# A change to a kernel

A Trainium2 kernel in raw Bass. Each change is traced through the code before it is run; then its result is given, and at the end why.

## The inputs

From the reference program:

~~~python
kernel_name = 'mk_dlrm_tower_d1_rec_r8_24e716'
~~~

The reference program's inputs, by name, type and shape:

~~~text
r_dense_features: float32 [512, 128]
ids: int32 [512, 26]
tbl_0: float32 [12500, 128]
tbl_1: float32 [1250, 128]
tbl_2: float32 [1250, 128]
tbl_3: float32 [1000, 128]
tbl_4: float32 [12500, 128]
tbl_5: float32 [125000, 128]
tbl_6: float32 [1250, 128]
tbl_7: float32 [12500, 128]
tbl_8: float32 [1250, 128]
tbl_9: float32 [1000, 128]
tbl_10: float32 [1000, 128]
tbl_11: float32 [1250, 128]
tbl_12: float32 [12500, 128]
tbl_13: float32 [12500, 128]
tbl_14: float32 [1250, 128]
tbl_15: float32 [1000, 128]
tbl_16: float32 [1000, 128]
tbl_17: float32 [1000, 128]
tbl_18: float32 [1250, 128]
tbl_19: float32 [12500, 128]
tbl_20: float32 [1250, 128]
tbl_21: float32 [1000, 128]
tbl_22: float32 [12500, 128]
tbl_23: float32 [12500, 128]
tbl_24: float32 [1000, 128]
tbl_25: float32 [1000, 128]
W_top1: float32 [607, 512]
b_top1: float32 [512]
W_top2: float32 [512, 256]
b_top2: float32 [256]
W_top3: float32 [256, 1]
~~~

## The kernel

This version passes the check below. Lines that stand in the diff are not repeated here, as marked.

~~~python
from contextlib import ExitStack
import concourse.bass as bass
from concourse import mybir
F32 = mybir.dt.float32
F32R = mybir.dt.float32r
# ... lines 6 to 30 stand in the diff
        for word in line.split():
            kind, what = word[0], word[1:]
            what, _, tile = what.partition(":")
# ... lines 34 to 53 stand in the diff
    UG = 16
    GT = 2
    UB = GB * UG
    NU = P // UB
# ... lines 58 to 92 stand in the diff
            k, top = KF, 4 * KF + 1
            if r == 0:
                yield k, k + 1, at + top, NF - top, KF - 1, at
                yield k + 1, k + 2, at + top + 4, NF - top - 4, KF - 2, at
            else:
                yield k, k + 2, at + top, NF - top, KF - 2, at
            if 4 * (KF + 2) + r < NCOL:
                yield k + 2, k + 3, at + top + 8, NF - top - 8, KF - 3, at
    def fold_to(i):
        for k0, k1, src, _, to, at in folds():
            if k0 <= i // 4 < k1 and src // 32 == i % 4:
# ... lines 104 to 140 stand in the diff
        def sem(name):
            return ctx.enter_context(nc.semaphore(name))
        ids_i = sb("ids_i", [P, T, NF - 1], I32)
# ... lines 144 to 156 stand in the diff
        b_2 = sb("b_2", [P, N2 // P])
        zeros = sb("zeros", [P, 1])
        ident = sb("ident", [P, P])
        ident_r = sb("ident_r", [NF - 1, NF - 1], F32R)
        row_i = sb("row_i", [P, R8], I32)
# ... lines 162 to 181 stand in the diff
        w_x_in = sem("w_x_in")
        w_2_in = sem("w_2_in")
        small_in = sem("small_in")
        rows_in = [[sem(f"rows_in{t}_{g}") for g in range(NG)] for t in range(T)]
        y_out = sem("y_out")
        zeros_ready = sem("zeros_ready")
        w_pair_zeroed = sem("w_pair_zeroed")
        ident_zeroed = sem("ident_zeroed")
        ident_ready = sem("ident_ready")
        row_i_ready = sem("row_i_ready")
        row_no_ready = sem("row_no_ready")
        pads_ready = sem("pads_ready")
        ids_f_ready = sem("ids_f_ready")
# ... lines 195 to 202 stand in the diff
        away_ready = sem("away_ready")
        hot_act = sem("hot_act")
        hot_used = sem("hot_used")
        group_ps = sem("group_ps")
        stored_dve = sem("stored_dve")
        stored_act = sem("stored_act")
# ... lines 209 to 217 stand in the diff
        h2_act = sem("h2_act")
        h2_dve = sem("h2_dve")
        y_ps = sem("y_ps")
        y_ready = sem("y_ready")
        def wait_stored(eng, s):
# ... lines 223 to 241 stand in the diff
        def h2_ps(m):
            return ps[:, H + m, BK - N2:BK - N2 + P]
        Y_PS = ps[:, H, BK - P:BK]
        def block_ps(c):
            return ps[:, H + c % 2, c // 2 * P:(c // 2 + 1) * P]
# ... lines 247 to 253 stand in the diff
        block = ctx.enter_context(nc.Block())
        @block.sync
        def _(sp):
            sp.dma_start(ids_i[:], ids.rearrange("(p t) f -> p t f", p=P)).then_inc(ids_in, 16)
# ... lines 258 to 301 stand in the diff
        @block.gpsimd
        def _(pool):
            nc.gpsimd.memset(ident[:], 0.0).then_inc(ident_zeroed, 1)
            nc.gpsimd.iota(row_i[:], pattern=[[1, R8]], base=0, channel_multiplier=R8).then_inc(row_i_ready, 1)
            pool.wait_ge(ident_zeroed, 1)
            nc.gpsimd.affine_select(out=ident[:], in_=ident[:], compare_op=ALU.not_equal, fill=1.0, base=0,
# ... lines 308 to 324 stand in the diff
        def _(act):
# ... lines 326 to 375 stand in the diff
                        nc.scalar.copy(dst, src)
                    nc.scalar.copy(*copies[-1]).then_inc(stored_act, 1)
                elif s[0] == "gram":
                    _, t, u = s
# ... lines 380 to 398 stand in the diff
                        act.wait_ge(l2_ps, 2 * (t - 1))
                    act.wait_ge(l1_ps, t * NB + c + 1)
                    nc.scalar.activation(h1_t[:, t % 2, c], block_ps(c), ACT.Relu).then_inc(h1_ready, 1)
                elif s[0] == "end":
                    t = s[1]
                    if t == 0:
                        act.wait_ge(small_in, 32)
                    act.wait_ge(l2_ps, 2 * t + 1)
                    if t >= 1:
                        act.wait_ge(y_ps, t)
                    nc.scalar.activation(h2_t[:, 0], h2_ps(0), ACT.Relu, bias=b_2[:, 0:1]).then_inc(h2_act, 1)
                elif s[0] == "y":
                    t = s[1]
                    act.wait_ge(y_ps, t + 1)
                    nc.scalar.copy(y[:, :, t], Y_PS[0:1]).then_inc(y_ready, 1)
# ... lines 414 to 420 stand in the diff
            nc.vector.tensor_copy(ident_r[:], ident[0:NF - 1, 0:NF - 1])
            dve.wait_ge(row_i_ready, 1)
# ... lines 423 to 457 stand in the diff
                    for dst, src in copies[:-1]:
                        nc.vector.tensor_copy(dst, src)
# ... lines 460 to 495 stand in the diff
                        dve.wait_ge(small_in, 32)
                    dve.wait_ge(l2_ps, 2 * t + 2)
                    if t >= 1:
                        dve.wait_ge(y_ps, t)
                    nc.vector.tensor_scalar(h2_t[:, 1], h2_ps(1), b_2[:, 1:2], 0.0, ALU.add, ALU.max).then_inc(h2_dve, 1)
        @block.tensor
        def _(pe):
# ... lines 503 to 521 stand in the diff
                    wait_stored(pe, banked[k - 2])
            def x_part(t, c):
                if t * NB + c >= 2:
# ... lines 525 to 560 stand in the diff
                    _, t, u = s
# ... lines 562 to 572 stand in the diff
                    for g in range(UG):
                        bank, col = GRAM + 2 * (u % 2) + g // BG, g % BG * GC
                        for q in range(0, GB, GT):
                            b0 = u * UB + g * GB + q
                            last = nc.tensor.matmul(ps[32 * q:32 * (q + GT), bank, col:col + GC],
# ... lines 578 to 596 stand in the diff
                    x_part(t, 0)
                elif s[0] == "l1":
                    _, t, c = s
                    cols = slice(c * P, (c + 1) * P)
                    if c >= 2:
                        x_part(t, c)
                    elif c == 0 and t < ND:
# ... lines 604 to 614 stand in the diff
                    t = s[1]
                    if t == 0:
                        pe.wait_ge(w_2_in, 16)
                    for m in range(N2 // P):
                        for c in range(NB):
                            if m == 0:
                                pe.wait_ge(h1_ready, t * NB + max(c + 1, NB - 1))
                            last = nc.tensor.matmul(h2_ps(m), w_2[:, c, m * P:(m + 1) * P], h1_t[:, t % 2, c],
                                                    start=c == 0, stop=c == NB - 1)
                        last.then_inc(l2_ps, 1)
                elif s[0] == "y":
                    t = s[1]
                    if t == 0:
                        pe.wait_ge(small_in, 32)
                    pe.wait_ge(h2_act, t + 1)
                    nc.tensor.matmul(Y_PS, w_3[:, 0:1].to_broadcast([P, P]), h2_t[:, 0], start=True, stop=False)
                    pe.wait_ge(h2_dve, t + 1)
                    nc.tensor.matmul(Y_PS, w_3[:, 1:2].to_broadcast([P, P]), h2_t[:, 1], start=False, stop=True).then_inc(y_ps, 1)
def kernel(**inputs):
    import numpy as _np
    import concourse.bacc as _bacc
    from concourse import mybir as _mybir
    from concourse.bass_utils import run_bass_kernel_spmd as _run
    nc = _bacc.Bacc("TRN2", target_bir_lowering=False, num_devices=1)
    arrays, aps = {}, {}
    tables = [f"tbl_{n}" for n in range(26)]
    for name in ["r_dense_features", "ids", *tables, "W_top1", "b_top1", "W_top2", "b_top2", "W_top3"]:
        a = _np.ascontiguousarray(inputs[name])
        arrays[f"in_{name}_dram"] = a
        aps[name] = nc.dram_tensor(f"in_{name}_dram", a.shape, _mybir.dt.from_np(a.dtype), kind="ExternalInput").ap()
    out = nc.dram_tensor("out_dram", (inputs["r_dense_features"].shape[0], 1), F32, kind="ExternalOutput").ap()
    dlrm_tower(nc, aps["r_dense_features"], aps["ids"], [aps[n] for n in tables], aps["W_top1"], aps["b_top1"],
               aps["W_top2"], aps["b_top2"], aps["W_top3"], out)
    r = _run(nc, [arrays], core_ids=[0])
    return r.results[0]["out_dram"]
~~~

## The check

Each version is built for the chip and then run in the instruction-level simulator with its race detector on. The run must end, and the outputs must be finite and agree with the reference within bounds. A version can fail by a data race, a semaphore race, a deadlock, NaN or inf, wrong values, a read of memory that it has not written, or a refusal by the build. The simulator fills memory that was never written with NaN and refuses most reads of bytes that still belong to an earlier tile.

## Change 1, to the kernel above

~~~diff
--- before.py
+++ after.py
@@ -6,25 +6,19 @@
 I32 = mybir.dt.int32
 ALU = mybir.AluOpType
 ACT = mybir.ActivationFunctionType
-AX = mybir.AxisListType
 P = 128
 SLOTS = 32
-ONEHOT = [10, 11, 16, 17, 18, 4]
-DOTS_FROM = 20
-GROUPS = [[[(0, 4)], [(19, 4)], [(23, 4)], [(4, 4)], [(12, 4)], [(8, 2)]],
-          [[(0, 4)], [(19, 4)], [(23, 4)], [(5, 3)], [(12, 4)], [(8, 2)]]]
+ONEHOT = [4, 10, 11, 16, 17, 18, 22, 25, 26]
+GROUPS = [[(0, 4)], [(12, 4)], [(5, 4)], [(9, 1), (19, 3)], [(23, 2)]]
 def features(group):
     return [f + k for f, n in group for k in range(n)]
 ORDER = [
-    "h h g0 h g1 h g2 h g3-5",
-    "u0 h u1 g0 h g1 h g2 h g3 h g4-5",
-    "u0-1 g0 h x0 l0:0 l1:0 g1 l2:0 l3:0 g2 e0 g3 d0-2:2 y0 x1 l0:1 l1:1 g4 d3-5:2 l2:1 g5 l3:1 e1",
-    "u0-1 y1 p2 d0-5:3 g0 x2 l0:2 g1 l1:2 g2 l2:2 g3 l3:2 e2 g4 y2 g5",
-    "u0-1 p3 x3 l0-3:3 e3 y3",
+    "h h g0 h g1 h g2 h g3 h g4 h h h",
+    "u0 g0 u1 g1 g2 g3 g4",
+    "u0-1 g0 x0 l0:0 l1:0 g1 l2:0 l3:0 g2 e0 g3 y0 x1 l0:1 l1:1 g4 l2:1 l3:1 e1",
+    "u0-1 y1 g0 x2 l0:2 g1 l1:2 g2 l2:2 g3 l3:2 e2 g4 y2",
+    "u0-1 x3 l0-3:3 e3 y3",
 ]
-def half_of(m):
-    n0 = len(ONEHOT) - 1
-    return (0, m) if m < n0 else (1, m - n0)
 def plan_steps():
     steps, hots = [], 0
     for t, line in enumerate(ORDER, -1):
@@ -34,20 +28,17 @@
             first, _, last = what.partition("-")
             for n in range(int(first or 0), int(last or first or 0) + 1):
                 if kind == "h":
-                    steps.append(("hot", *half_of(hots)))
+                    steps.append(("hot", 0, hots))
                     hots += 1
                 else:
-                    steps.append({"g": ("group", t + 1, n), "u": ("gram", t, n),
-                                  "l": ("l1", int(tile or 0), n), "e": ("end", n), "y": ("y", n),
-                                  "d": ("dot", int(tile or 0), n), "p": ("pairs", n), "x": ("x", n)}[kind])
+                    steps.append({"g": ("group", t + 1, n), "u": ("gram", t, n), "l": ("l1", int(tile or 0), n),
+                                  "e": ("end", n), "y": ("y", n), "x": ("x", n)}[kind])
     return steps
 def dlrm_tower(nc, dense, ids, tables, w1, b1, w2, b2, w3, out):
     B, D = dense.shape
     NF = len(tables) + 1
     N1, N2 = w2.shape
     T = B // P
-    HT = T // 2
-    HB = HT * P
     NCOL = NF - 1
     NQ = (NCOL + 3) // 4
     GB = 4
@@ -58,35 +49,38 @@
     GC = GT * NCOL
     BK = 512
     BG = UG // 2
-    assert BG * GC <= BK
-    NOHS = (len(ONEHOT) - 1, len(ONEHOT))
+    assert BG * GC <= BK and B == BK
+    NH = len(ONEHOT)
     R8 = 8
     RP = tables[ONEHOT[0] - 1].shape[0] // R8
-    NG = len(GROUPS[0])
+    NG = len(GROUPS)
     NPAIR = NF * (NF - 1) // 2
-    ACT_ONLY = 1
     ND = 2
-    ACT_CHUNKS = (2, 4, 7)
-    OHB = 16
+    ACT_CHUNKS = (3, 6)
+    DVE_CHUNKS = tuple(c for c in range(R8) if c not in ACT_CHUNKS)
+    OHB = 10
     RAW = 2
-    gathered = [f for g in GROUPS[0] for f in features(g) if f]
-    assert D == P and N1 == BK and sorted(gathered + ONEHOT[:-1]) == list(range(1, NF))
+    SPLIT = 2
+    gathered = [f for g in GROUPS for f in features(g) if f]
+    assert D == P and N1 == BK and sorted(gathered + ONEHOT) == list(range(1, NF))
     assert all(tables[f - 1].shape[0] == R8 * RP for f in ONEHOT) and w1.shape[0] == 2 * D + NPAIR
-    assert {f for g in GROUPS[1] for f in features(g) if f} == set(gathered) - set(ONEHOT)
     steps = plan_steps()
-    banked = [s for s in steps if s[0] in ("hot", "group", "pairs")]
+    banked = [s for s in steps if s[0] in ("hot", "group")]
     def bank_of(s):
         return banked.index(s) % 2
     def stored_by_act(s):
-        return s[0] != "group" or s[1] >= 1 or s[2] not in (0, 2)
+        return s[0] == "hot" or s[2] in ((1, 3, 4) if s[1] == 0 else (0, 2, 4))
     def stored_count(s):
         return sum(stored_by_act(b) == stored_by_act(s) for b in banked[:banked.index(s) + 1])
     def pair_row(i):
         return D + i * NF - i * (i + 1) // 2
     NB = N1 // P
-    SPREAD = tables[ONEHOT[0] - 1].shape[0] // R8 // 16 * 16
+    SPREAD = RP // 16 * 16
     KF = 4
     FOLDED_ONES = 3 * P // 4 + NF - 1 - 4 * KF
+    ONES_AT = 32 * (NCOL % 4)
+    def depth(k):
+        return ONES_AT + 1 if k == NQ - 1 else P
     def folds():
         for r in range(4):
             at = P // 4 * r
@@ -104,37 +98,8 @@
                 return to + i // 4 - k0, at + 32 * (i % 4) + i + 1 - src
     assert all(m <= 4 * (to + k - k0) + at // 32 + 1 for k0, k1, _, m, to, at in folds() for k in range(k0, k1))
     PACKS = len(list(folds())) + 1
-    NDOT = NF - 1 - DOTS_FROM
-    PARTS = []
-    for first, n in ((0, NDOT // 2), (NDOT // 2, NDOT - NDOT // 2)):
-        PARTS.append((first, n, sum(NDOT - i for i in range(first, first + n)), P // 4 * len(PARTS)))
-    ONES_AT = PARTS[1][3] + PARTS[1][2]
-    NPD = ONES_AT + 1
-    assert DOTS_FROM == 4 * KF + 4 and PARTS[0][2] <= 4 * KF + 1 and NPD - PARTS[1][3] <= 4 * KF + 2
-    dot_rows = gathered.index(DOTS_FROM)
-    assert gathered[dot_rows:dot_rows + NDOT + 1] == list(range(DOTS_FROM, NF))
-    def dot_at(i):
-        first, _, _, at = PARTS[i >= PARTS[1][0]]
-        return at + sum(NDOT - k for k in range(first, i))
-    def dots_done(t, i, a):
-        def parts(m):
-            return -(-(NDOT - m) // (NDOT // 2))
-        return (t - ND) * sum(map(parts, range(NDOT))) + sum(map(parts, range(i))) + a // (NDOT // 2)
-    def act_stores(t, q):
-        return q >= (0, 2, 2, 2)[t]
-    def act_builds(h, c):
-        return h == 0 and c in ACT_CHUNKS
-    def chunks_built(h, n, c, on_act):
-        return sum(act_builds(a, k) == on_act
-                   for a in range(h + 1) for m in range(NOHS[0] if a < h else n + 1)
-                   for k in range(R8 if (a, m) != (h, n) else c + 1))
-    def next_hot(s):
-        m = s[1] * NOHS[0] + s[2] + 1
-        return half_of(m) if m < sum(NOHS) else None
-    def groups_of(t):
-        return GROUPS[t // HT]
-    def chunk_no(h, n, c):
-        return (h * NOHS[0] + n) * R8 + c
+    def act_stores(q):
+        return q >= 2
     with ExitStack() as ctx:
         def sb(name, shape, dt=F32):
             return ctx.enter_context(nc.sbuf_tensor(name, shape, dt))
@@ -144,13 +109,11 @@
         ids_f = sb("ids_f", [P, T, NF - 1])
         ids_t = sb("ids_t", [NF - 1, B], F32R)
         x_rows = sb("x_rows", [P, T, D])
-        rows = sb("rows", [P, 2, len(gathered), D])
+        rows = sb("rows", [P, T, len(gathered), D])
         emb_t = sb("emb_t", [P, T, P, SLOTS])
         z = sb("z", [P, 2, NQ, P])
-        w_pair = sb("w_pair", [P, KF + 1, N1])
+        w_pair = sb("w_pair", [P, NQ, N1])
         w_fold = sb("w_fold", [P, KF, N1])
-        prod = sb("prod", [P, NDOT // 2, D])
-        dots = sb("dots", [P, 2, NPD])
         w_x = sb("w_x", [P, N1])
         w_2 = sb("w_2", [P, N1 // P, N2])
         w_3 = sb("w_3", [P, N2 // P])
@@ -162,20 +125,20 @@
         row_no = sb("row_no", [P, R8])
         neg_row = sb("neg_row", [P, R8])
         tab = sb("tab", [P, RAW, R8, D])
-        tab_hi = sb("tab_hi", [P, NOHS[1], R8, D], F32R)
-        tab_lo = sb("tab_lo", [P, NOHS[1], R8, D], F32R)
-        hot = sb("hot", [P, OHB, HB], F32R)
-        away = sb("away", [P, 2, HB])
+        tab_hi = sb("tab_hi", [P, SPLIT, R8, D], F32R)
+        tab_lo = sb("tab_lo", [P, SPLIT, R8, D], F32R)
+        hot = sb("hot", [P, OHB, B], F32R)
+        away = sb("away", [P, 2, B])
         h1_t = sb("h1_t", [P, 2, NB, P])
         w_xb = h1_t[:, 1].rearrange("p c b -> p (c b)")
         h2_t = sb("h2_t", [P, N2 // P, P])
         y = sb("y", [1, P, T])
         ps = ctx.enter_context(nc.psum_tensor("ps", [P, 8, BK], F32))
         ROT, GRAM, H = 0, 2, 6
-        IDV, IDA = (2, 6), 4
+        IDB = 6
         ids_in = sem("ids_in")
         x_in = sem("x_in")
-        tab_in = [sem(f"tab_in{n}") for n in range(NOHS[1])]
+        tab_in = [sem(f"tab_in{n}") for n in range(NH)]
         w_pair_in = sem("w_pair_in")
         w_fold_in = sem("w_fold_in")
         folded = [sem(f"folded{t}") for t in range(ND)]
@@ -195,8 +158,7 @@
         ids_t_ps = sem("ids_t_ps")
         ids_t_ready = sem("ids_t_ready")
         w_x_ready = sem("w_x_ready")
-        ids_bc_dve = sem("ids_bc_dve")
-        ids_bc_act = sem("ids_bc_act")
+        ids_bc = sem("ids_bc")
         hi_ready = sem("hi_ready")
         lo_ready = sem("lo_ready")
         hot_dve = sem("hot_dve")
@@ -209,9 +171,6 @@
         gram_ps = sem("gram_ps")
         z_dve = sem("z_dve")
         z_act = sem("z_act")
-        prod_ready = sem("prod_ready")
-        dots_ready = sem("dots_ready")
-        dots_ps = sem("dots_ps")
         l1_ps = sem("l1_ps")
         h1_ready = sem("h1_ready")
         l2_ps = sem("l2_ps")
@@ -223,19 +182,17 @@
             eng.wait_ge(stored_act if stored_by_act(s) else stored_dve, stored_count(s))
         def wait_z(eng, units):
             eng.wait_ge(z_act, units)
-            if units > ACT_ONLY * NU:
-                eng.wait_ge(z_dve, units - ACT_ONLY * NU)
+            eng.wait_ge(z_dve, units)
         def wait_z_free(eng, t):
             eng.wait_ge(l1_ps, (t - 1) * NB)
         def z_copies(t, u):
             bank = GRAM + 2 * (u % 2)
             for q in range(GB):
                 for r in range(4):
-                    cols = NCOL if t < ND else DOTS_FROM
-                    nq = len(range(r, cols, 4))
+                    nq = len(range(r, NCOL, 4))
                     own = q % GT * NCOL
                     src = ps[32 * q:32 * q + SLOTS, bank:bank + 2, 0:BG * GC].rearrange(
-                        "p k (g c) -> p k g c", g=BG)[:, :, :, own + r:own + cols:4]
+                        "p k (g c) -> p k g c", g=BG)[:, :, :, own + r:own + NCOL:4]
                     dst = z[32 * r:32 * r + SLOTS, t % 2, 0:nq, u * UB:(u + 1) * UB].rearrange(
                         "p n (k g b) -> p k g b n", k=2, b=GB)[:, :, :, q, :]
                     yield q, src, dst
@@ -247,7 +204,7 @@
         def group_copies(s):
             _, t, g = s
             m = 0
-            for f0, n in groups_of(t)[g]:
+            for f0, n in GROUPS[g]:
                 yield (emb_t[:, t, :, f0:f0 + n],
                        ps[:, ROT + bank_of(s), m * P:(m + n) * P].rearrange("p (f b) -> p b f", f=n))
                 m += n
@@ -258,44 +215,50 @@
             def load_table(n):
                 if n >= RAW:
                     sp.wait_ge(lo_ready, n - RAW + 1)
-                f = ONEHOT[n]
-                lines = tables[f - 1].rearrange("(p c) d -> p c d", c=R8)
+                lines = tables[ONEHOT[n] - 1].rearrange("(p c) d -> p c d", c=R8)
                 for p0, p1 in ((0, SPREAD), (SPREAD, RP)):
                     sp.dma_start(tab[p0:p1, n % RAW], lines[p0:p1]).then_inc(tab_in[n], 16)
-            for n in range(NOHS[0]):
+            def load_pairs(first, last):
+                for i in range(first, last):
+                    at = 32 * (i % 4)
+                    sp.dma_start(w_pair[at + i + 1:at + NF, i // 4, :],
+                                 w1[pair_row(i):pair_row(i) + NF - 1 - i, :]).then_inc(w_pair_in, 16)
+            for n in range(3):
                 load_table(n)
             sp.dma_start(w_x[:], w1[0:D, :]).then_inc(w_x_in, 16)
             sp.dma_start(w_xb, w1[D + NPAIR:, :]).then_inc(w_x_in, 16)
+            load_table(3)
+            sp.wait_ge(w_pair_zeroed, 1)
+            load_pairs(0, 8)
+            load_table(4)
+            load_pairs(8, 16)
+            load_table(5)
+            load_pairs(16, NCOL)
+            sp.dma_start(w_pair[ONES_AT:ONES_AT + 1, NQ - 1, :],
+                         b1.rearrange("(a n) -> a n", a=1)).then_inc(w_pair_in, 16)
+            load_table(6)
             sp.dma_start(w_2[:], w2.rearrange("(c p) n -> p c n", p=P)).then_inc(w_2_in, 16)
             with nc.allow_non_contiguous_dma(reason="two short columns"):
                 sp.dma_start(b_2[:], b2.rearrange("(m p) -> p m", p=P)).then_inc(small_in, 16)
                 sp.dma_start(w_3[:], w3.rearrange("(m p) a -> p (m a)", p=P)).then_inc(small_in, 16)
-            sp.wait_ge(w_pair_zeroed, 1)
-            for i in range(DOTS_FROM):
-                at = 32 * (i % 4)
-                sp.dma_start(w_pair[at + i + 1:at + NF, i // 4, :],
-                             w1[pair_row(i):pair_row(i) + NF - 1 - i, :]).then_inc(w_pair_in, 16)
-            for first, _, n, at in PARTS:
-                w0 = pair_row(DOTS_FROM + first)
-                sp.dma_start(w_pair[at:at + n, KF, :], w1[w0:w0 + n, :]).then_inc(w_pair_in, 16)
-            sp.dma_start(w_pair[ONES_AT:NPD, KF, :], b1.rearrange("(a n) -> a n", a=1)).then_inc(w_pair_in, 16)
-            load_table(NOHS[0])
-            sp.wait_ge(w_pair_in, 16 * (DOTS_FROM + 3))
+            load_table(7)
+            sp.wait_ge(w_pair_in, 16 * (NCOL + 1))
             sp.dma_start(w_fold[:], w_pair[:, 0:KF, :]).then_inc(w_fold_in, 16)
+            load_table(8)
             sp.wait_ge(w_fold_in, 16)
             for i in range(4 * KF, NCOL):
                 k, at = fold_to(i)
                 sp.dma_start(w_fold[at:at + NF - 1 - i, k, :],
                              w1[pair_row(i):pair_row(i) + NF - 1 - i, :]).then_inc(w_fold_in, 16)
-            sp.dma_start(w_fold[FOLDED_ONES:FOLDED_ONES + 1, KF - 1, :], b1.rearrange("(a n) -> a n", a=1)).then_inc(w_fold_in, 16)
+            sp.dma_start(w_fold[FOLDED_ONES:FOLDED_ONES + 1, KF - 1, :],
+                         b1.rearrange("(a n) -> a n", a=1)).then_inc(w_fold_in, 16)
             for t in range(ND):
                 wait_z(sp, (t + 1) * NU)
                 for k0, k1, src, m, to, at in folds():
                     sp.dma_start(z[at:at + m, t % 2, to:to + k1 - k0, :],
                                  z[src:src + m, t % 2, k0:k1, :]).then_inc(folded[t], 16)
-                at = 32 * (NCOL % 4)
                 sp.dma_start(z[FOLDED_ONES:FOLDED_ONES + 1, t % 2, KF - 1, :],
-                             z[at:at + 1, t % 2, NQ - 1, :]).then_inc(folded[t], 16)
+                             z[ONES_AT:ONES_AT + 1, t % 2, NQ - 1, :]).then_inc(folded[t], 16)
             sp.wait_ge(y_ready, T)
             sp.dma_start(out.rearrange("b a -> a b"), y[:].rearrange("a p t -> a (p t)")).then_inc(y_out, 16)
             sp.wait_ge(y_out, 16)
@@ -308,17 +271,15 @@
                                     pattern=[[-1, P]], channel_multiplier=1).then_inc(ident_ready, 1)
             pool.wait_ge(ids_in, 16)
             for t in range(T):
-                if t >= 2:
-                    pool.wait_ge(group_ps, (t - 1) * NG)
-                for g, group in enumerate(groups_of(t)):
+                for g, group in enumerate(GROUPS):
                     fetched = [f for f in features(group) if f]
                     for n, f in enumerate(fetched):
                         if n == 1 and g:
-                            pool.wait_ge(rows_in[t][g - 1], 16 * sum(a > 0 for a in features(groups_of(t)[g - 1])))
+                            pool.wait_ge(rows_in[t][g - 1], 16 * sum(a > 0 for a in features(GROUPS[g - 1])))
                         elif n == 1 and t:
-                            pool.wait_ge(rows_in[t - 1][NG - 1], 16 * len(features(groups_of(t - 1)[NG - 1])))
+                            pool.wait_ge(rows_in[t - 1][NG - 1], 16 * len(features(GROUPS[NG - 1])))
                         pool.indirect_dma_start(
-                            out=rows[:, t % 2, gathered.index(f), :], out_offset=None, in_=tables[f - 1],
+                            out=rows[:, t, gathered.index(f), :], out_offset=None, in_=tables[f - 1],
                             in_offset=bass.IndirectOffsetOnAxis(ids_i[:, t, f - 1:f], 0),
                         ).then_inc(rows_in[t][g], 16)
         @block.scalar
@@ -326,50 +287,47 @@
             act.dma_start(x_rows[:], dense.rearrange("(p t) d -> p t d", p=P)).then_inc(x_in, 16)
             act.wait_ge(zeros_ready, 1)
             nc.scalar.copy(w_pair[:].rearrange("p k n -> p (k n)"),
-                           zeros[:].to_broadcast([P, (KF + 1) * N1])).then_inc(w_pair_zeroed, 1)
+                           zeros[:].to_broadcast([P, NQ * N1])).then_inc(w_pair_zeroed, 1)
             def split_hi(n):
                 act.wait_ge(tab_in[n], 32)
-                nc.scalar.copy(tab_hi[0:RP, n], tab[0:RP, n % RAW]).then_inc(hi_ready, 1)
-            def build_hots(h, n):
-                act.wait_ge(ids_bc_act, n + 1)
-                def one_hot(c):
-                    a = chunks_built(h, n, c, True)
-                    act.wait_ge(away_ready, a)
-                    k = chunk_no(h, n, c)
+                if n >= SPLIT:
+                    act.wait_ge(hot_used, (n - SPLIT + 1) * R8)
+                nc.scalar.copy(tab_hi[0:RP, n % SPLIT], tab[0:RP, n % RAW]).then_inc(hi_ready, 1)
+            def build_hots(n):
+                act.wait_ge(ids_bc, n + 1)
+                if n == 0:
+                    act.wait_ge(row_no_ready, 1)
+                for m, c in enumerate(ACT_CHUNKS):
+                    a = n * len(ACT_CHUNKS) + m
+                    if a >= 2:
+                        act.wait_ge(hot_act, a - 1)
+                    nc.scalar.activation(away[0:RP, a % 2], ps[0:RP, IDB + n % 2, :], ACT.Abs,
+                                         bias=neg_row[0:RP, c:c + 1]).then_inc(away_ready, 1)
+                for m, c in enumerate(ACT_CHUNKS):
+                    a = n * len(ACT_CHUNKS) + m
+                    k = n * R8 + c
+                    act.wait_ge(away_ready, a + 1)
                     if k >= OHB:
                         act.wait_ge(hot_used, k - OHB + 1)
                     nc.scalar.activation(hot[0:RP, k % OHB], away[0:RP, a % 2], ACT.Relu, bias=1.0,
                                          scale=-1.0).then_inc(hot_act, 1)
-                for m, c in enumerate(ACT_CHUNKS):
-                    a = chunks_built(h, n, c, True)
-                    if a == 1:
-                        act.wait_ge(row_no_ready, 1)
-                    if a > 2:
-                        act.wait_ge(hot_act, a - 2)
-                    nc.scalar.activation(away[0:RP, a % 2], ps[0:RP, IDA + n % 2, 0:HB], ACT.Abs,
-                                         bias=neg_row[0:RP, c:c + 1]).then_inc(away_ready, 1)
-                    if m:
-                        one_hot(ACT_CHUNKS[m - 1])
-                one_hot(ACT_CHUNKS[-1])
             def store_hot(s):
-                _, h, n = s
-                act.wait_ge(hot_used, chunk_no(h, n, R8 - 1) + 1)
-                nc.scalar.copy(emb_t[:, h * HT:(h + 1) * HT, :, ONEHOT[n]],
-                               ps[:, ROT + bank_of(s), 0:HB].rearrange("p (t b) -> p t b", t=HT)).then_inc(stored_act, 1)
+                _, _, n = s
+                act.wait_ge(hot_used, (n + 1) * R8)
+                nc.scalar.copy(emb_t[:, :, :, ONEHOT[n]],
+                               ps[:, ROT + bank_of(s), :].rearrange("p (t b) -> p t b", t=T)).then_inc(stored_act, 1)
             split_hi(0)
-            build_hots(0, 0)
+            build_hots(0)
             split_hi(1)
             for s in steps:
                 if s[0] == "hot":
-                    ahead = next_hot(s)
-                    if ahead and ahead[0] == 0:
-                        build_hots(*ahead)
-                        if ahead[1] + 1 < NOHS[0]:
-                            split_hi(ahead[1] + 1)
-                    if s == ("hot", 1, 2):
-                        split_hi(NOHS[0])
+                    n = s[2]
+                    if n + 1 < NH:
+                        build_hots(n + 1)
                     store_hot(s)
-                if s[0] == "group" and stored_by_act(s):
+                    if n + 2 < NH:
+                        split_hi(n + 2)
+                elif s[0] == "group" and stored_by_act(s):
                     act.wait_ge(group_ps, s[1] * NG + s[2] + 1)
                     copies = list(group_copies(s))
                     for dst, src in copies[:-1]:
@@ -380,19 +338,10 @@
                     act.wait_ge(gram_ps, t * NU + u + 1)
                     if u == 0 and t >= 2:
                         wait_z_free(act, t)
-                    last = None
                     for q, src, dst in z_copies(t, u):
-                        if act_stores(t, q):
+                        if act_stores(q):
                             last = nc.scalar.copy(dst, src)
                     last.then_inc(z_act, 1)
-                elif s[0] == "pairs":
-                    t = s[1]
-                    act.wait_ge(dots_ps, t - ND + 1)
-                    wait_z(act, (t + 1) * NU)
-                    for _, _, n, at in PARTS:
-                        n += at + n == ONES_AT
-                        last = nc.scalar.copy(z[at:at + n, t % 2, KF, :], ps[at:at + n, ROT + bank_of(s), 0:P])
-                    last.then_inc(stored_act, 1)
                 elif s[0] == "l1":
                     _, t, c = s
                     if c == 0 and t >= 2:
@@ -414,7 +363,7 @@
         @block.vector
         def _(dve):
             nc.vector.memset(zeros[:], 0.0).then_inc(zeros_ready, 1)
-            nc.vector.memset(emb_t[:, 0:HT, :, NF:], 0.0)
+            nc.vector.memset(emb_t[:, 0:2, :, NF:], 0.0)
             dve.wait_ge(ids_in, 16)
             nc.vector.tensor_copy(ids_f[:], ids_i[:]).then_inc(ids_f_ready, 1)
             dve.wait_ge(ident_ready, 1)
@@ -423,35 +372,33 @@
             nc.vector.tensor_scalar(neg_row[:], row_i[:], -1.0, None, ALU.mult)
             nc.vector.tensor_copy(row_no[:], row_i[:]).then_inc(row_no_ready, 1)
             dve.wait_ge(ids_t_ps, 1)
-            nc.vector.tensor_copy(ids_t[:], ps[0:NF - 1, IDV[1], :]).then_inc(ids_t_ready, 1)
+            nc.vector.tensor_copy(ids_t[:], ps[0:NF - 1, IDB + 1, :]).then_inc(ids_t_ready, 1)
             dve.wait_ge(row_no_ready, 1)
             def split_lo(n):
                 dve.wait_ge(hi_ready, n + 1)
-                nc.vector.tensor_tensor(tab_lo[0:RP, n], tab[0:RP, n % RAW], tab_hi[0:RP, n].bitcast(F32),
+                nc.vector.tensor_tensor(tab_lo[0:RP, n % SPLIT], tab[0:RP, n % RAW], tab_hi[0:RP, n % SPLIT].bitcast(F32),
                                         ALU.subtract).then_inc(lo_ready, 1)
-            def build_hots(h, n):
-                dve.wait_ge(ids_bc_dve, h * NOHS[0] + n + 1)
-                for c in range(R8):
-                    if h == 0 and c == 3:
+            def build_hots(n):
+                dve.wait_ge(ids_bc, n + 1)
+                for m, c in enumerate(DVE_CHUNKS):
+                    if m == 2:
                         split_lo(n)
-                    if not act_builds(h, c):
-                        k = chunk_no(h, n, c)
-                        if k >= OHB:
-                            dve.wait_ge(hot_used, k - OHB + 1)
-                        nc.vector.tensor_scalar(hot[0:RP, k % OHB], ps[0:RP, IDV[h] + n % 2, 0:HB], row_no[0:RP, c:c + 1],
-                                                None, ALU.is_equal).then_inc(hot_dve, 1)
-            build_hots(0, 0)
-            nc.vector.memset(emb_t[:, HT:, :, NF:], 0.0)
-            nc.vector.memset(dots[:, :, PARTS[0][2]:PARTS[1][3]], 0.0)
-            nc.vector.memset(dots[:, :, ONES_AT:], 1.0)
-            at = 32 * (NCOL % 4)
-            nc.vector.memset(z[at:at + 1, :, NQ - 1, :], 1.0).then_inc(pads_ready, 1)
+                    k = n * R8 + c
+                    if k >= OHB:
+                        dve.wait_ge(hot_used, k - OHB + 1)
+                    nc.vector.tensor_scalar(hot[0:RP, k % OHB], ps[0:RP, IDB + n % 2, :], row_no[0:RP, c:c + 1],
+                                            None, ALU.is_equal).then_inc(hot_dve, 1)
+            build_hots(0)
             for s in steps:
                 if s[0] == "hot":
-                    if s == ("hot", 1, 3):
-                        split_lo(NOHS[0])
-                    if next_hot(s):
-                        build_hots(*next_hot(s))
+                    n = s[2]
+                    if n + 1 < NH:
+                        build_hots(n + 1)
+                    else:
+                        nc.vector.memset(emb_t[:, 2:, :, NF:], 0.0)
+                        nc.vector.memset(z[ONES_AT:ONES_AT + 1, :, NQ - 1, :], 1.0).then_inc(pads_ready, 1)
+                        dve.wait_ge(w_x_in, 32)
+                        nc.vector.tensor_tensor(w_x[:], w_x[:], w_xb, ALU.add).then_inc(w_x_ready, 1)
                 elif s[0] == "group" and not stored_by_act(s):
                     dve.wait_ge(group_ps, s[1] * NG + s[2] + 1)
                     copies = list(group_copies(s))
@@ -460,36 +407,13 @@
                     nc.vector.tensor_copy(*copies[-1]).then_inc(stored_dve, 1)
                 elif s[0] == "gram":
                     _, t, u = s
-                    if (t, u) == (0, 0):
-                        dve.wait_ge(w_x_in, 32)
-                        nc.vector.tensor_tensor(w_x[:], w_x[:], w_xb, ALU.add).then_inc(w_x_ready, 1)
-                    if t < ACT_ONLY:
-                        continue
                     dve.wait_ge(gram_ps, t * NU + u + 1)
                     if u == 0 and t >= 2:
                         wait_z_free(dve, t)
-                    mine = [(dst, src) for q, src, dst in z_copies(t, u) if not act_stores(t, q)]
-                    for dst, src in mine[:-1]:
-                        nc.vector.tensor_copy(dst, src)
-                    nc.vector.tensor_copy(*mine[-1]).then_inc(z_dve, 1)
-                elif s[0] == "dot":
-                    _, t, i = s
-                    if i == 0:
-                        for g, group in enumerate(groups_of(t)):
-                            if max(features(group)) >= DOTS_FROM:
-                                dve.wait_ge(rows_in[t][g], 16 * len(features(group)))
-                    left = rows[:, t % 2, dot_rows + i:dot_rows + i + 1, :]
-                    for a in range(0, NDOT - i, NDOT // 2):
-                        n = min(NDOT // 2, NDOT - i - a)
-                        if dots_done(t, i, a):
-                            dve.wait_ge(dots_ready, dots_done(t, i, a))
-                        right = dot_rows + i + 1 + a
-                        nc.vector.tensor_tensor(prod[:, 0:n], left.to_broadcast([P, n, D]), rows[:, t % 2, right:right + n, :],
-                                                ALU.mult).then_inc(prod_ready, 1)
-                        dve.wait_ge(prod_ready, dots_done(t, i, a) + 1)
-                        at = dot_at(i) + a
-                        nc.vector.tensor_reduce(out=dots[:, t % 2, at:at + n], in_=prod[:, 0:n],
-                                                axis=AX.X, op=ALU.add).then_inc(dots_ready, 1)
+                    for q, src, dst in z_copies(t, u):
+                        if not act_stores(q):
+                            last = nc.vector.tensor_copy(dst, src)
+                    last.then_inc(z_dve, 1)
                 elif s[0] == "end":
                     t = s[1]
                     if t == 0:
@@ -503,19 +427,15 @@
             pe.wait_ge(ids_f_ready, 1)
             pe.wait_ge(ident_ready, 1)
             for t in range(T):
-                last = nc.tensor.transpose(ps[0:NF - 1, IDV[1], t * P:(t + 1) * P], ids_f[:, t], ident[:])
+                last = nc.tensor.transpose(ps[0:NF - 1, IDB + 1, t * P:(t + 1) * P], ids_f[:, t], ident[:])
             last.then_inc(ids_t_ps, 1)
-            def broadcast_ids(h, n):
+            def broadcast_ids(n):
                 f = ONEHOT[n] - 1
-                picks = ident_r[:, f:f + 1].to_broadcast([NF - 1, P])
                 if n >= 2:
-                    pe.wait_ge(hot_dve, chunks_built(h, n - 2, R8 - 1, False))
-                    if h == 0:
-                        pe.wait_ge(hot_act, chunks_built(0, n - 2, R8 - 1, True))
-                cols = ids_t[:, h * HB:(h + 1) * HB]
-                nc.tensor.matmul(ps[:, IDV[h] + n % 2, 0:HB], picks, cols, start=True, stop=True).then_inc(ids_bc_dve, 1)
-                if h == 0:
-                    nc.tensor.matmul(ps[:, IDA + n % 2, 0:HB], picks, cols, start=True, stop=True).then_inc(ids_bc_act, 1)
+                    pe.wait_ge(hot_dve, (n - 1) * len(DVE_CHUNKS))
+                    pe.wait_ge(hot_act, (n - 1) * len(ACT_CHUNKS))
+                nc.tensor.matmul(ps[:, IDB + n % 2, :], ident_r[:, f:f + 1].to_broadcast([NF - 1, P]), ids_t[:],
+                                 start=True, stop=True).then_inc(ids_bc, 1)
             def wait_bank(s):
                 k = banked.index(s)
                 if k >= 2:
@@ -525,36 +445,36 @@
                     pe.wait_ge(h1_ready, t * NB + c - 1)
                 nc.tensor.matmul(block_ps(c), w_x[:, c * P:(c + 1) * P], emb_t[:, t, :, 0], start=True, stop=False)
             pe.wait_ge(ids_t_ready, 1)
-            broadcast_ids(0, 0)
-            broadcast_ids(0, 1)
+            broadcast_ids(0)
+            broadcast_ids(1)
             for s in steps:
                 if s[0] == "hot":
-                    _, h, n = s
+                    n = s[2]
                     wait_bank(s)
-                    if h == 0 or n == NOHS[0]:
-                        pe.wait_ge(hi_ready, n + 1)
-                    bank = ps[:, ROT + bank_of(s), 0:HB]
+                    pe.wait_ge(hi_ready, n + 1)
+                    bank = ps[:, ROT + bank_of(s), :]
                     for c in range(R8):
-                        on_act = act_builds(h, c)
-                        pe.wait_ge(hot_act if on_act else hot_dve, chunks_built(h, n, c, on_act))
-                        one_hot = hot[0:RP, chunk_no(h, n, c) % OHB]
-                        nc.tensor.matmul(bank, tab_hi[0:RP, n, c], one_hot, start=c == 0, stop=False)
-                        if (h == 0 or n == NOHS[0]) and c == 0:
+                        if c in ACT_CHUNKS:
+                            pe.wait_ge(hot_act, n * len(ACT_CHUNKS) + ACT_CHUNKS.index(c) + 1)
+                        else:
+                            pe.wait_ge(hot_dve, n * len(DVE_CHUNKS) + DVE_CHUNKS.index(c) + 1)
+                        one_hot = hot[0:RP, (n * R8 + c) % OHB]
+                        nc.tensor.matmul(bank, tab_hi[0:RP, n % SPLIT, c], one_hot, start=c == 0, stop=False)
+                        if c == 0:
                             pe.wait_ge(lo_ready, n + 1)
-                        nc.tensor.matmul(bank, tab_lo[0:RP, n, c], one_hot,
+                        nc.tensor.matmul(bank, tab_lo[0:RP, n % SPLIT, c], one_hot,
                                          start=False, stop=c == R8 - 1).then_inc(hot_used, 1)
-                    m = h * NOHS[0] + n + 2
-                    if m < sum(NOHS):
-                        broadcast_ids(*half_of(m))
+                    if n + 2 < NH:
+                        broadcast_ids(n + 2)
                 elif s[0] == "group":
                     _, t, g = s
-                    feats = features(groups_of(t)[g])
+                    feats = features(GROUPS[g])
                     if 0 in feats:
                         pe.wait_ge(x_in, 16)
                     pe.wait_ge(rows_in[t][g], 16 * (len(feats) - (0 in feats)))
                     wait_bank(s)
                     for m, f in enumerate(feats):
-                        src = rows[:, t % 2, gathered.index(f), :] if f else x_rows[:, t]
+                        src = rows[:, t, gathered.index(f), :] if f else x_rows[:, t]
                         last = nc.tensor.transpose(ps[:, ROT + bank_of(s), m * P:(m + 1) * P], src, ident[:])
                     last.then_inc(group_ps, 1)
                 elif s[0] == "gram":
@@ -562,11 +482,8 @@
                     if u == 0:
                         if t == 0:
                             pe.wait_ge(pads_ready, 1)
-                        for b in [("group", t, g) for g in range(NG)] + [("hot", t // HT, NOHS[t // HT] - 1)]:
+                        for b in [("group", t, g) for g in range(NG)] + [("hot", 0, NH - 1)]:
                             wait_stored(pe, b)
-                        if t == 0:
-                            pe.wait_ge(hot_dve, chunks_built(0, NOHS[0] - 1, R8 - 1, False))
-                            pe.wait_ge(hot_act, chunks_built(0, NOHS[0] - 1, R8 - 1, True))
                     k = t * NU + u
                     if k >= 2:
                         wait_z(pe, k - 1)
@@ -578,19 +495,15 @@
                                                     emb_t[:, t, b0:b0 + GT, :].rearrange("p b f -> p (b f)"),
                                                     emb_t[:, t, b0:b0 + GT, 0:NCOL], start=True, stop=True)
                     last.then_inc(gram_ps, 1)
-                elif s[0] == "pairs":
-                    t = s[1]
-                    pe.wait_ge(dots_ready, dots_done(t + 1, 0, 0))
-                    wait_bank(s)
-                    nc.tensor.transpose(ps[0:NPD, ROT + bank_of(s), 0:P], dots[:, t % 2], ident[:]).then_inc(dots_ps, 1)
                 elif s[0] == "x":
                     t = s[1]
                     if t == 0:
-                        pe.wait_ge(hot_dve, chunks_built(1, NOHS[1] - 1, R8 - 1, False))
+                        pe.wait_ge(hot_dve, NH * len(DVE_CHUNKS))
+                        pe.wait_ge(hot_act, NH * len(ACT_CHUNKS))
                         pe.wait_ge(w_x_ready, 1)
                         pe.wait_ge(w_fold_in, 16 * (NCOL - 4 * KF + 2))
                     if t == ND:
-                        pe.wait_ge(w_pair_in, 16 * (DOTS_FROM + 3))
+                        pe.wait_ge(w_pair_in, 16 * (NCOL + 1))
                     if t >= 1:
                         pe.wait_ge(y_ready, t)
                     x_part(t, 1)
@@ -604,11 +517,9 @@
                         pe.wait_ge(folded[t], 16 * PACKS)
                     elif c == 0:
                         wait_z(pe, (t + 1) * NU)
-                    weights, nk = (w_fold, KF) if t < ND else (w_pair, KF + 1)
+                    weights, nk = (w_fold, KF) if t < ND else (w_pair, NQ)
                     for k in range(nk):
-                        if (c, k) == (0, KF):
-                            wait_stored(pe, ("pairs", t))
-                        last = nc.tensor.matmul(block_ps(c), weights[:, k, cols], z[:, t % 2, k, :],
+                        last = nc.tensor.matmul(block_ps(c), weights[0:depth(k), k, cols], z[0:depth(k), t % 2, k, :],
                                                 start=False, stop=k == nk - 1)
                     last.then_inc(l1_ps, 1)
                 elif s[0] == "end":
~~~

### Trace

1. Hunks in order.
   - Constants: ONEHOT grows to nine features, GROUPS flattens to five groups, ORDER loses its `d` and `p` steps, and `half_of` goes.
   - Sizes: HT and HB go; SPLIT=2, OHB=10, ACT_CHUNKS=(3,6), DVE_CHUNKS, ONES_AT and `depth` are new. The dot helpers go and `act_stores(q)` becomes q >= 2.
   - SBUF: `rows` is [P,T,17,D], `w_pair` has NQ chunks, `tab_hi/lo` have 2 slots, `hot` is [P,10,512], `away` is [P,2,512]; `prod` and `dots` go.
   - PSUM and semaphores: IDV and IDA become `IDB = 6`; `ids_bc_dve` and `ids_bc_act` become `ids_bc`; the dot semaphores go.
   - SP: tables interleave with the w_pair loads. Pool: the `group_ps` wait goes.
   - ACT, DVE and PE: one-hot building over all 512 columns, split slots reused, pairs steps removed, `depth(k)` operands.

2. Feature cover. GROUPS give 1,2,3,12,13,14,15,5,6,7,8,9,19,20,21,23,24, which is 17; ONEHOT gives 4,10,11,16,17,18,22,25,26, which is 9. Together they are 1..26, so the assert holds. The first ORDER line has 2+1+1+1+1+3 = 9 `h`, matching NH. Groups of tile t+1 appear on line t, before tile t+1's grams.

3. Space, with T=4, NF=27, NQ=7 and N2=256 (h2_t has two blocks used). Large items in bytes: emb_t 65536, rows 34816, hot 20480, w_pair 14336, tab, tab_hi and tab_lo 24576, w_fold 8192, z 7168, w_2 4096, away 4096, h1_t 4096; the remainder is near 11 KiB. The total is about 198200, against about 212992 usable. More than 5 KiB remains, so it fits.

4. Rows reuse. Was the removed `pool.wait_ge(group_ps, ...)` needed? `rows[:, t, ...]` now has a slot per tile for t=0..3, so nothing is overwritten. Closed.

5. One-hot ring. Slot k%10 for k=8n+c waits `hot_used >= k - 9`. For n=1, c=7, k=15 it waits for 6; PE hot 0 raises hot_used to 8, needing only chunks built by `build_hots(0)`. For n=8, c=7, k=71 it waits for 62, inside hot 7. Does DVE at step hot 7 block PE hot 7? Those chunks came from build_hots(7) a step earlier, and the ROT store two entries back also lies earlier. No cycle.

6. Split slots. `split_hi(n)` waits `hot_used >= (n-1)*8`, so hots 0..n-2 are finished before slot n%2 is rewritten. tab_lo is rewritten after `hi_ready >= n+1`, so it inherits that order. ACT calls split_hi(n+2) after store_hot(n), whose wait is the same (n+1)*8. DVE's `split_lo(2)`, in build_hots(2) at step hot 1, needs hi_ready 3, which ACT gives after store_hot(0); PE hot 0 does not depend on it. SP's `load_table(3)` waits lo_ready 2, given in build_hots(1). Each closes.

7. Away slots. a=2 (n=1) waits `hot_act >= 1`, so away[0] was consumed; a=17 waits 16. The Relu waits `away_ready >= a+1`. Closed.

8. Weights and z. w_pair DMAs number 26+1 = 27, and waits use 16*(NCOL+1) = 432. w_fold has 1+10+1 = 12, equal to NCOL-16+2. ONES_AT = 32*(26%4) = 64, depth(6) = 65: z rows 0..31 and 32..63 of chunk 6 come from r=0 and r=1 with nq=7, row 64 from the 1.0 memset; r=2 and 3 have nq=6, so row 64 is not overwritten. w_pair rows 0..64 of chunk 6 are zeroed and then loaded. Nothing unwritten is read.

9. Gram banks. z copies read quadrant q from banks 2+2(u%2); ACT takes q 2,3 and DVE takes q 0,1. The Trainium skill's PSUM page states that different quadrants of one bank can be used by two engines at once, so this closes. wait_z now needs both semaphores per unit, and each engine increments once per unit. The count is right from t=0.

10. Do H banks 6,7 clash with ID banks 6,7? Step `x`, t=0, waits `hot_dve >= 9*6` and `hot_act >= 9*2`, so all readers of the broadcasts are finished before x_part writes. At the start, ids_t is copied from bank 7 before `ids_t_ready`. PE's broadcast n waits (n-1)*6 and (n-1)*2, covering n-2's readers. PE against readers is ordered.

11. Is ACT ordered against DVE on those same banks? PE issues one matmul to `ps[:, IDB + n % 2, :]` with `.then_inc(ids_bc, 1)`. ACT does `act.wait_ge(ids_bc, n + 1)`, then reads `ps[0:RP, IDB + n % 2, :]` in Abs. DVE does `dve.wait_ge(ids_bc, n + 1)`, then reads `ps[0:RP, IDB + n % 2, :]` in is_equal. For n=0 both target bank 6, partitions 0..RP-1, all 512 columns, and start on the same increment. ACT then also needs `row_no_ready`, which DVE passed earlier, so it adds no separation.
   - DVE runs chunks 0,1,2,4,5,7, six full-bank reads (split_lo comes after two); ACT runs two full-bank reads. Does anything alternate them? ACT's waits before Abs are ids_bc, row_no_ready and hot_act; DVE's before is_equal are ids_bc, hi_ready inside split_lo, and hot_used. None orders one engine's bank 6 read after the other's.
   - For n=1 bank 7, and so on to n=8 bank 6, the same pairing repeats.

12. Does a read against a read matter? The Trainium skill's PSUM page states that ScalarE and VectorE reads of one bank and quadrant at once raise PSUM_COLLISION, reads against reads included. The removed code broadcast twice, to IDV banks and IDA banks, under two semaphores, which kept the engines apart; the change removed that separation. Elsewhere the kernel splits by quadrant (step 9) or by bank (h2_ps(0) on ACT, h2_ps(1) on DVE).

13. Weighing. Counts, ring reuse, space, cover and initialisation closed. The open access is the shared ID bank, unordered from the first one-hot on, at n=0, before any other doubtful place. The one uncertainty is whether the check flags two reads; values would otherwise come out right. The forecast is a PSUM bank conflict between ACT and DVE.

Verdict before the run: it fails with a data race (chance of passing: 33 in 100).

### Result

The version failed with a data race.

~~~text
PsumBankConflict: PSUM bank conflict (core 0): Activation READ(ps) and the earlier DVE READ(ps) both use PSUM bank 6, partitions 0-31, and nothing orders them: the earlier instruction is DVE instruction #9 and engine Activation is only synchronized with DVE instructions through #7.
Prior Instruction I-693 : DVE TensorScalarPtr out=[dt.float32r@hot_set+512:[[5120, 125], [1, 512]]] in=[dt.float32@ps_set+3072:[[4096, 125], [1, 512]], dt.float32@row_no_set+1:[[8, 125], [1, 1]]] op0=AluOpType.is_equal reverse0=False op1=AluOpType.bypass reverse1=False apply_transpose=False is_tensor_scalar_addr=False is_scalar_tensor_tensor=False is_tensor_tensor_scan=False negate_second_output=False  update:S[hot_dve]++1
Current Instruction I-389 : ACT Activation wait:S[row_no_ready]>=1 out=[dt.float32@away_set:[[1024, 125], [1, 512]]] in=[dt.float32@ps_set+3072:[[4096, 125], [1, 512]], dt.float32@neg_row_set+3:[[8, 125], [1, 1]], 1, 0] func=ActivationFunctionType.Abs  update:S[away_ready]++1
~~~

## Trying a fix

Step 11 found this. The message's ACT Abs with `neg_row_set+3` is chunk 3, its DVE is_equal with `row_no_set+1` chunk 1, both for n=0 in bank 6. A repair can give ACT its own banks; 4 and 5 stay free until the grams.

~~~diff
--- before.py
+++ after.py
@@ -136,5 +136,5 @@
         ps = ctx.enter_context(nc.psum_tensor("ps", [P, 8, BK], F32))
         ROT, GRAM, H = 0, 2, 6
-        IDB = 6
+        IDB, IDA = 6, 4
         ids_in = sem("ids_in")
         x_in = sem("x_in")
@@ -302,5 +302,5 @@
                     if a >= 2:
                         act.wait_ge(hot_act, a - 1)
-                    nc.scalar.activation(away[0:RP, a % 2], ps[0:RP, IDB + n % 2, :], ACT.Abs,
+                    nc.scalar.activation(away[0:RP, a % 2], ps[0:RP, IDA + n % 2, :], ACT.Abs,
                                          bias=neg_row[0:RP, c:c + 1]).then_inc(away_ready, 1)
                 for m, c in enumerate(ACT_CHUNKS):
@@ -435,6 +435,8 @@
                     pe.wait_ge(hot_dve, (n - 1) * len(DVE_CHUNKS))
                     pe.wait_ge(hot_act, (n - 1) * len(ACT_CHUNKS))
-                nc.tensor.matmul(ps[:, IDB + n % 2, :], ident_r[:, f:f + 1].to_broadcast([NF - 1, P]), ids_t[:],
-                                 start=True, stop=True).then_inc(ids_bc, 1)
+                for bank in (IDB + n % 2, IDA + n % 2):
+                    last = nc.tensor.matmul(ps[:, bank, :], ident_r[:, f:f + 1].to_broadcast([NF - 1, P]), ids_t[:],
+                                            start=True, stop=True)
+                last.then_inc(ids_bc, 1)
             def wait_bank(s):
                 k = banked.index(s)
~~~

DVE keeps banks 6 and 7, ACT reads 4 and 5, and one increment follows both matmuls in PE order. Each rewrite already waits on `hot_dve` and `hot_act`. The new risk is the gram writes to banks 4 and 5, but PE's last hot step waits for `hot_act` 18 before any gram. SBUF is unchanged. A later fault that the first stop hid remains possible. Chance of passing: 85 in 100.

The patched version passed the check.

The pass confirms that giving ACT its own banks removes the conflict; the patched version was not run on a chip. It is a cure: ACT and DVE no longer read the same broadcast bank. It gives up the change's single broadcast, with two matmuls per table, as `broadcast_ids` issued before the change where h = 0. Since one `ids_bc` increment follows the second matmul, DVE also waits for ACT's copy, which the two semaphores before the change did not ask.

## Why change 1 failed

The deciding rule is in the Trainium skill's PSUM page: two engines on one bank and quadrant must not overlap, reads included. Before the change, `IDV` and `IDA` gave DVE and ACT separate banks while both built chunks (h = 0); for h = 1 only DVE built them.

The skill page measured read against read as an error with status 1004 and mostly wrong data, so on a chip the outputs would be at risk where the reads overlap.

The trace in hindsight. Steps 11 and 12 decided it, and both hold. Recounted: six DVE and two ACT reads per table, 17 gathered plus 9 one-hot features, 27 `w_pair` loads (432), 12 `w_fold` loads, ring waits 6 and 62, and a space total near 198,200 bytes. Step 1 is wrong to call `OHB`, `ACT_CHUNKS` and `ONES_AT` new, since all three names stood before and the change redefines them. Step 13's remark that values would otherwise come out right can hold only of the simulator. The first result settles step 13's doubt whether the check flags two reads: it does.

To carry over. When a change lets two engines access one PSUM bank in the same quadrant, check whether anything orders the two accesses against each other, even where both only read. A shared wait on the producer does not, and unordered accesses can collide. Accesses to different banks or different quadrants need no such order.
